# A change to a kernel

A Trainium2 kernel in raw Bass. Each change is traced through the code before it is run; then its result is given, and at the end why.

## The inputs

From the reference program:

~~~python
kernel_name = 'mk_adj_ffn_d1_adj_256_29fe9d'
_drawn_inputs = setup_inputs
def setup_inputs(seed: int = 0):
    np.random.seed(seed)
    _w = jnp.asarray
    def _rec_inputs():
        import jax
        import jax.numpy as jnp
        _gk = jax.random.key(seed)
        x = -0.0005207 + 1.001 * jax.random.normal(jax.random.fold_in(_gk, 1), (8192, 256), jnp.float32)
        _a = jax.random.bernoulli(jax.random.fold_in(_gk, 2), 0.000488281, (8192, 8192))
        adj = _a.astype(jnp.int32)
        return x, adj
    x, adj = _rec_inputs()
    def _L0_gnn_setup():
        import jax, jax.numpy as jnp
        import numpy as np
        ALPHA = 0.2
        MASK_VAL = -9000000000000000.0
        key = jax.random.key(seed)
        k1, k2, k3, k4 = jax.random.split(key, 4)
        N, Fin, Fout = (8192, 256, 256)
        h = jax.random.normal(k1, (N, Fin), dtype=jnp.float32)
        adj = jax.random.randint(k2, (N, N), 0, 2, dtype=jnp.int32)
        W = jax.random.normal(k3, (Fin, Fout), dtype=jnp.float32) * 0.06
        a = jax.random.normal(k4, (2 * Fout, 1), dtype=jnp.float32) * 0.06
        return {'h': h, 'adj': adj, 'W': W, 'a': a}
    _L0_gnn_all = _L0_gnn_setup()
    _L0_gnn_in = {k: v for k, v in _L0_gnn_all.items() if k in ('W', 'a', )}
    del _L0_gnn_all
    def _L0_ffn_setup():
        import jax, jax.numpy as jnp
        import numpy as np
        B, K, D = (512, 16, 256)
        E = 32
        H = int(D * 0.25)
        key = jax.random.key(seed)
        ks = jax.random.split(key, 7)
        d_rs = D ** (-0.5)
        h_rs = H ** (-0.5)
        x = jax.random.normal(ks[0], (B, K, D), dtype=jnp.float32)
        router_w = jax.random.uniform(ks[1], (E, D), jnp.float32, -d_rs, d_rs)
        router_b = jax.random.uniform(ks[2], (E,), jnp.float32, -d_rs, d_rs)
        W1 = jax.random.uniform(ks[3], (E, D, H), jnp.float32, -h_rs, h_rs)
        b1 = jax.random.uniform(ks[4], (E, H), jnp.float32, -h_rs, h_rs)
        W2 = jax.random.uniform(ks[5], (E, H, D), jnp.float32, -d_rs, d_rs)
        b2 = jax.random.uniform(ks[6], (E, D), jnp.float32, -d_rs, d_rs)
        return {'x': x, 'router_w': router_w, 'router_b': router_b, 'W1': W1, 'b1': b1, 'W2': W2, 'b2': b2}
    _L0_ffn_all = _L0_ffn_setup()
    _L0_ffn_in = {k: v for k, v in _L0_ffn_all.items() if k in ('router_w', 'router_b', 'W1', 'b1', 'W2', 'b2', )}
    del _L0_ffn_all
    return {
        "x": x,
        "adj": adj,
        "L0_gnn_W": _L0_gnn_in["W"],
        "L0_gnn_a": _L0_gnn_in["a"],
        "L0_ffn_router_w": _L0_ffn_in["router_w"],
        "L0_ffn_router_b": _L0_ffn_in["router_b"],
        "L0_ffn_W1": _L0_ffn_in["W1"],
        "L0_ffn_b1": _L0_ffn_in["b1"],
        "L0_ffn_W2": _L0_ffn_in["W2"],
        "L0_ffn_b2": _L0_ffn_in["b2"],
    }
def setup_inputs(seed=0):
    import zlib
    import numpy as np
    out = dict(_drawn_inputs(seed))
    spreads = {}
    factors = {'L0_ffn_b1': 6.415}
    for name, (base, spread) in spreads.items():
        noise = np.random.default_rng([zlib.crc32(name.encode()), seed]).standard_normal(out[name].shape)
        drawn = base * np.exp(spread * noise) if base else spread * noise
        out[name] = jnp.asarray(drawn.astype(out[name].dtype))
    for name, factor in factors.items():
        out[name] = (out[name] * factor).astype(out[name].dtype)
    return out
~~~

## The kernel

This version passes the check below. Parts that the changes do not touch are left out, as marked.

~~~python
import concourse.bass as bass
from concourse import mybir
from collections import namedtuple
from contextlib import ExitStack
P = 128
D = 256
DH = D // P
E = 32
H = 64
ROW = 260
Q = 4
TOP = 8
K = 16
KD = 5
KT = K - KD
GATHERS = KD + 1
RING = 12
STORES = 3
TAIL = 3
THIRDS = 3
# ... lines 21 to 23 left out
GROUP = 8
# ... lines 25 to 29 left out
Does = namedtuple("Does", "ahead search decode attend fetch prepare post place")
def gat_moe(nc, x, adj, gW, ga, rw, rb, W1, b1, W2, b2, out, table, region):
    f32, i32, u32 = mybir.dt.float32, mybir.dt.int32, mybir.dt.uint32
    bf16, f8 = mybir.dt.bfloat16, mybir.dt.float8e4
    ALU, ACT, AX = mybir.AluOpType, mybir.ActivationFunctionType, mybir.AxisListType
    N = x.shape[0]
    NS = N // P
    NG = NS // GROUP
    LAG = NG // 2
    C = N // Q
    WORDS = C // FOLD
# ... lines 41 to 43 left out
    DIGITS = (BASE ** PAIRS - 1) // (BASE - 1)
    NONE_WORD = 0.9375 - 2 * DIGITS
# ... lines 46 to 52 stand in the diff
            return ctx.enter_context(nc.sbuf_tensor(name, shape, dt))
        def ps(name, shape, dt=f32):
            return ctx.enter_context(nc.psum_tensor(name, shape, dt))
        def sem(name):
            return ctx.enter_context(nc.semaphore(name))
# ... lines 58 to 60 left out
        before = sb("before", [P, P], bf16)
# ... lines 62 to 77 left out
        minus_half = sb("minus_half", [P, GROUP])
# ... lines 79 to 97 left out
        diag = sb("diag", [P, 8, P])
# ... lines 99 to 101 left out
        s1 = sb("s1", [P, NS])
        s2 = sb("s2", [P, NS])
        raw_all = sb("raw_all", [P, THIRDS * 2 * C], i32)
# ... lines 105 to 122 left out
        slot_col = [sb(f"slot_col{i}", [P, KT]) for i in range(2)]
        slot_key = sb("slot_key", [P, 1])
        slot_pick = sb("slot_pick", [P, KT])
        slot_s = sb("slot_s", [P, KT])
        slot_p = sb("slot_p", [P, 1])
        begun = sb("begun", [P, P])
        to_slot = [sb(f"to_slot{i}", [P, P]) for i in range(2)]
        to_row = [sb(f"to_row{i}", [P, P]) for i in range(2)]
# ... lines 131 to 138 stand in the diff
        mx = sb("mx", [P, 1])
        nmx = sb("nmx", [P, 1])
# ... lines 141 to 143 left out
        table_rows_sb = [G_all[:, i * GROUP:(i + 1) * GROUP, :] for i in range(2)]
        hh = sb("hh", [P, D])
        um = sb("um", [P, D])
        ex = sb("ex", [P, D])
# ... lines 148 to 154 stand in the diff
        lmax = sb("lmax", [P, TOP])
        lidx = sb("lidx", [P, TOP], u32)
        ef = sb("ef", [P, 1])
        oh = sb("oh", [P, E], bf16)
        count = sb("count", [P, E])
        c2 = sb("c2", [P, E])
        c3 = sb("c3", [P, E])
        posf = sb("posf", [P, 1])
        posu = [sb(f"posu{i}", [P, 1], u32) for i in range(2)]
        nbi = sb("nbi", [P, E], i32)
        nbj = sb("nbj", [P, E], i32)
        cum = [sb(f"cum{i}", [P, E // 2 + E]) for i in range(3)]
        le = sb("le", [P, E])
        le2 = sb("le2", [P, E])
# ... lines 169 to 173 left out
        scores = raw_all[:, 0:N].bitcast(f32)
# ... lines 175 to 180 left out
        free = raw_all[:, N:N + 2 * C].bitcast(f32)
        xb = [free[:, i * ROW:(i + 1) * ROW] for i in range(RING)]
# ... lines 183 to 191 left out
        psO = [ps(f"psO{i}", [P, 512]) for i in range(2)]
# ... lines 193 to 218 left out
        raw_in = [sem(f"raw_in{b}") for b in range(THIRDS)]
# ... lines 220 to 230 left out
        v_slot = sem("v_slot")
        v_slot_s = sem("v_slot_s")
# ... lines 233 to 239 stand in the diff
        v_diag = sem("v_diag")
        pe_o = sem("pe_o")
        a_h = sem("a_h")
        v_post = sem("v_post")
        v_place = sem("v_place")
        a_ex = sem("a_ex")
        pl_rs2 = sem("pl_rs2")
        pe_t2 = sem("pe_t2")
        a_x2 = sem("a_x2")
# ... lines 249 to 255 stand in the diff
        d_wh = sem("d_wh")
        d_v = sem("d_v")
# ... lines 258 to 262 left out
        xb_in = [sem(f"xb_in{i}") for i in range(RING)]
# ... lines 264 to 271 left out
        y_out = [sem(f"y_out{i}") for i in range(STORES)]
# ... lines 273 to 277 left out
        def groups(eng, step):
            for g in range(NG):
                step(g, g % 2, g // 2, g > 0, g + 1 < NG)
# ... lines 281 to 298 stand in the diff
                for u in range(u0, u1):
                    step(u, u % 2, does(u), divmod(u + first, THIRDS))
            def loop(u0, u1):
                assert u0 % 2 == 0 and (u1 - u0) % 6 == 0
                with eng.Fori(0, (u1 - u0) // 6) as i:
                    for c in range(6):
                        turn, rest = divmod(u0 + first + c, THIRDS)
                        step(i * 6 + (u0 + c), c % 2, does(u0), (i * 2 + turn, rest))
            peeled(0, 4)
            loop(4, NS - LAG - 2)
            peeled(NS - LAG - 2, NS + 2)
        def half_place(strip, h):
            turn, rest = strip
            n = 2 * rest + h
            return n % THIRDS, turn * 2 + n // THIRDS
# ... lines 314 to 322 left out
        def blocks_loop(eng, stages):
            def step(i, r, turn):
                for stage, lag in stages:
                    if not isinstance(i, int) or 0 <= i - lag < BLOCKS:
                        stage(i - lag, (r - lag) % RING, turn if lag <= r else turn - 1)
            eng.wait_ge(v_plan, PLAN_STEPS)
# ... lines 329 to 336 left out
            with eng.If(steps > TURNS * RING):
                for i in range(TURNS * RING, BLOCKS + TAIL):
                    step(i, i % RING, i // RING)
# ... lines 340 to 342 left out
        def _(sp):
            sp.dma_start(w_raw[:, :, :], gW.rearrange("(h p) n -> p h n", p=P)).then_inc(w_in, 16)
            def load_group(g, par, i):
# ... lines 346 to 348 left out
                sp.dma_start(x_sb[:, bass.ds(g * GROUP, GROUP), :],
                             x[bass.ds(g * GROUP * P, GROUP * P), :].rearrange("(r p) d -> p r d", p=P)
                             ).then_inc(xg_in[par], 16)
            def load_half(t, strip, h):
                b, count = half_place(strip, h)
# ... lines 354 to 360 stand in the diff
            def group(g, par, i, behind, ahead):
                load_group(g, par, i)
                load_half(i, divmod(i, THIRDS), par)
            groups(sp, group)
            load_strip(LAG, divmod(LAG, THIRDS))
            def load_weights(part):
# ... lines 367 to 372 left out
                quarter = E // LAG
# ... lines 374 to 378 left out
            def load_pads(part):
                for e in range(part * E // LAG, (part + 1) * E // LAG):
                    at = e // 2 * SPAN + e % 2 * (SPAN - P)
                    sp.dma_start(region[at:at + P, :], pad_row[:, :]).then_inc(pad_out, 16)
            def step(u, par, do, strip):
                if do.ahead:
                    load_strip(u + LAG + 1, strip)
                if isinstance(u, int) and NS - LAG <= u < NS:
                    load_weights(u - NS + LAG)
                    load_pads(u - NS + LAG)
# ... lines 389 to 392 left out
            with sp.If(flag > 0):
                def dense(t, par):
                    with sp.Fori(0, NS) as b:
                        sp.wait_ge(d_v, t * DV_STRIP + b * DV_A + 1)
                        sp.nop(nofuse=True)
                        sp.dma_start(adj_block[:, :], adj[bass.ds(t * P, P), bass.ds(b * P, P)]).then_inc(d_in, 16)
                        sp.wait_ge(d_in, (t * NS + b) * 16 + 16)
                        sp.nop(nofuse=True)
                    with sp.Fori(0, NS) as b:
                        sp.wait_ge(d_v, t * DV_STRIP + NS * DV_A + 2 + b * 2 + 1)
                        sp.nop(nofuse=True)
                        sp.dma_start(G[0][:, 0, :], table[bass.ds(b * P, P), :]).then_inc(d_wh, 16)
# ... lines 405 to 407 left out
                    sp.nop(nofuse=True)
# ... lines 409 to 428 stand in the diff
                sp.nop(nofuse=True)
                sp.dma_start(xb[r][:, :], region[bass.ds(row, P), :]).then_inc(xb_in[r], 16)
            blocks_loop(sp, [(load_block, 0)])
        @block.gpsimd
        def _(pool):
# ... lines 434 to 436 left out
            pool.memset(minus_half[:, :], -0.5).then_inc(consts, 1)
# ... lines 438 to 467 left out
            def inverse_stds(g):
                pool.wait_ge(v_var, g + 1)
                pool.nop(nofuse=True)
                pool.tensor_tensor(rs[g % 2][:, :], ve[:, :], minus_half[:, :], ALU.pow).then_inc(pl_rs, 1)
# ... lines 472 to 474 left out
            pool.dma_start(region[NULL_ROW:NULL_ROW + P, :], pad_row[:, :]).then_inc(null_out, 16)
            last_row = pool.to_reg(N - 1)
            mean_row = pool.to_reg(N)
            last_region_row = pool.to_reg(NULL_ROW - 1)
# ... lines 479 to 501 left out
            pool.dma_start(table[N:N + 1, :], mean_sb[:, :]).then_inc(mean_out, 16)
# ... lines 503 to 506 left out
            pool.wait_ge(tab_out[1], 16 * GROUP // CHUNK * NG // 2)
# ... lines 508 to 551 stand in the diff
            flag = pool.value_load(flag_i[0:1, 0:1], min_val=0, max_val=4 * P)
# ... lines 553 to 559 stand in the diff
                pool.wait_ge(v_y, b + 1 + RING)
                pool.nop(nofuse=True)
                pool.indirect_dma_start(
                    out=out[:, :], out_offset=bass.IndirectOffsetOnAxis(ap=tok[r % STORES][:, 0:1], axis=0),
                    in_=yb[r % STORES][:, :], in_offset=None, bounds_check=last_row, oob_is_err=False
                ).then_inc(y_out[r % STORES], 16)
            steps = blocks_loop(pool, [(store_block, TAIL)])
            with pool.If(steps > TURNS * RING):
                for k in range(STORES):
                    pool.wait_ge(y_out[k], 16 * ((BLOCKS + STORES - 1 - k) // STORES))
                    pool.nop(nofuse=True)
            with pool.If(steps < TURNS * RING + 1):
                rows_out = pool.value_load(steps_i[0:1, 1:2], min_val=16, max_val=16 * BLOCKS)
                for k in range(STORES):
# ... lines 574 to 576 left out
        def _(act):
# ... lines 578 to 594 left out
            def signs(t, par, q, strip, bytes=range(2)):
                b, count = half_place(strip, q // 2)
                act.wait_ge(raw_in[b], count * 16 + 16)
# ... lines 598 to 611 left out
            def attention_sum(w, par):
                act.wait_ge(pe_o, w + 3)
                act.wait_ge(v_post, w * VP + VP + 2)
                act.activation(hh[:, :], psO[par][:, 0:D], ACT.Copy, scale=rden[par][:, 0:1]).then_inc(a_h, 1)
# ... lines 616 to 625 left out
            def count_tail(u, par):
                act.wait_ge(pe_slot, u + 1)
                act.wait_ge(v_dec, u * VD + VD)
                with nc.allow_low_precision(reason="counts of at most 11 are exact"):
                    act.activation(tail_sign[par][:, :], keys[:, bass.ds(u, 1), KD:K].rearrange("p o k -> p (o k)"), ACT.Sign,
                                   accum_out=tails[:, bass.ds(u, 1)]).then_inc(a_tail, 1)
# ... lines 632 to 637 left out
            def step(u, par, do, strip):
                if do.post:
                    attention_sum(u - 1, 1 - par)
                if do.prepare:
                    count_tail(u + 2, par)
                if do.ahead:
                    signs(u + LAG + 1, 1 - par, 0, strip)
                if do.place:
                    transposes2(u - 2)
                if do.ahead:
                    signs(u + LAG + 1, 1 - par, 1, strip)
                if do.attend:
                    softmax_exp(u)
                if do.post:
                    elu_exp(u - 1)
                if do.ahead:
                    signs(u + LAG + 1, 1 - par, 2, strip)
                    signs(u + LAG + 1, 1 - par, 3, strip)
# ... lines 656 to 658 left out
            with act.If(flag > 0):
                def dense(t, par):
                    with act.Fori(0, NS) as b:
                        act.wait_ge(d_v, t * DV_STRIP + NS * DV_A + 2 + b * 2 + 1)
                        act.activation(diag[:, 1, :], scores[:, bass.ds(b * P, P)], ACT.Exp, bias=nmx[:, 0:1],
                                       accum_out=dsum[:, bass.ds(b, 1)]).then_inc(d_a, 1)
# ... lines 665 to 686 left out
            act.wait_ge(ffn_in, 16 * (2 + 3 * LAG))
# ... lines 688 to 690 left out
        def _(v):
# ... lines 692 to 695 left out
            v.sem_inc(v_y, RING)
# ... lines 697 to 702 left out
            for q in range(Q):
                v.memset(word_no[P // 2:P, q, :], q * C / 2 / UNIT)
            v.memset(most_words[:, :], NONE_WORD).then_inc(v_const, 1)
            v.memset(pad_row[:, 0:D + 2], 0.0)
# ... lines 707 to 718 stand in the diff
                v.wait_ge(pe_w, h + 1)
                v.tensor_copy(w_t[:, h, :], psT[:, 0:D]).then_inc(v_w, 1)
            for h in range(DH):
                v.tensor_copy(w_aug[:, h, 0:D], w_raw[:, h, :]).then_inc(v_w, 1)
            def search(t, q):
                v.wait_ge(pe_fold, t * 2 + q // 2 + 5)
                if q == 0 and (not isinstance(t, int) or t):
# ... lines 726 to 741 left out
            def decode_words(t):
                at = t * VD
                v.wait_ge(v_dec, at + 3)
                v.tensor_scalar(word_i[:, :], word16[:, :], float(4 * DIGITS), float(UNIT), ALU.add, ALU.mult).then_inc(v_dec, 1)
# ... lines 746 to 751 left out
            def decode_columns(t):
                at = t * VD
                v.wait_ge(v_dec, at + 6)
                v.scalar_tensor_tensor(out=code[:, :].rearrange("p (n r) -> p n r", r=FOLD),
                                       in0=bits[:, :, FOLD:FOLD + 1].to_broadcast([P, K, FOLD]), scalar=-2.0,
                                       in1=code_base[:, :, :], op0=ALU.mult, op1=ALU.add).then_inc(v_dec, 1)
            def decode_keys(t):
                at = t * VD
                v.wait_ge(v_dec, at + 7)
                v.scalar_tensor_tensor(out=key[:, :].rearrange("p (n r) -> p n r", r=FOLD), in0=bits[:, :, 0:FOLD], scalar=0.0,
                                       in1=code[:, :].rearrange("p (n r) -> p n r", r=FOLD),
                                       op0=ALU.is_gt, op1=ALU.mult).then_inc(v_dec, 1)
# ... lines 764 to 778 left out
            def decode_keep(t):
                at = t * VD
                v.wait_ge(v_dec, at + 11)
                v.tensor_copy(keys[:, bass.ds(t, 1), :], key16[:, :].unsqueeze(1)).then_inc(v_dec, 1)
            def x_rows(s):
                return x_sb[:, bass.ds(s, 1), :].rearrange("p o d -> p (o d)")
            def group_stats(g, par, i, r):
# ... lines 786 to 788 left out
                v.bn_stats(st[:, r, :], x_rows(g * GROUP + r)).then_inc(v_st, 1)
# ... lines 790 to 796 left out
            def table_rows(g, par, i, r):
# ... lines 798 to 804 left out
                v.tensor_scalar(table_rows_sb[par][:, r, 0:D + 2], psW[r % 2][:, 0:D + 2], rs[par][:, r:r + 1], None,
                                ALU.mult).then_inc(v_wh, 1)
                if r == GROUP - 1:
                    v.wait_ge(v_wh, g * GROUP + GROUP + 2)
                    v.tensor_copy(s2[:, bass.ds(g * GROUP, GROUP)], table_rows_sb[par][:, :, D])
                    v.tensor_copy(s1[:, bass.ds(g * GROUP, GROUP)], table_rows_sb[par][:, :, D + 1]).then_inc(v_s, 1)
            def prepare(g, par, i, behind, ahead):
# ... lines 812 to 847 left out
            for h in range(DH):
                v.wait_ge(pe_w, DH + 2)
                v.scalar_tensor_tensor(out=w_aug[:, h, :], in0=psW[1][:, 0:D + 2], scalar=-1.0 / D, in1=w_aug[:, h, :],
                                       op0=ALU.mult, op1=ALU.add).then_inc(v_w, 1)
# ... lines 852 to 854 left out
            for k in range(2):
                v.tensor_scalar(word_no[0:P // 2, :, k * half:(k + 1) * half],
                                slot_no[0:P // 2, 0:half].unsqueeze(1).to_broadcast([P // 2, Q, half]),
                                float(k * half), 1.0 / UNIT, ALU.add, ALU.mult).then_inc(v_fold_w, 1)
# ... lines 859 to 865 left out
            v.tensor_scalar(mean_sb[:, 0:D + 1], psL[0:1, 0:D + 1], 1.0 / N, None, ALU.mult).then_inc(v_wh, 1)
            v.wait_ge(rb_in, 16)
            v.wait_ge(v_s, NG)
            def indices(u, par):
                v.wait_ge(v_dec, u * VD + VD)
                v.tensor_scalar(idx[par][:, 0:KD], keys[:, bass.ds(u, 1), 0:KD].rearrange("p o k -> p (o k)"), -1.0, float(N),
                                ALU.mult, ALU.add).then_inc(v_idx, 1)
            def slots_of_rows(u, par):
# ... lines 874 to 878 left out
                if not isinstance(u, int) or u >= 2:
                    v.wait_ge(pe_slot_p, u - 1)
                v.scalar_tensor_tensor(out=to_slot[par][:, :], in0=slot_no[:, :], scalar=tail_row[par][:, KT + 1:KT + 2],
                                       in1=begun[:, :], op0=ALU.is_lt, op1=ALU.mult).then_inc(v_to_slot, 1)
            def rows_of_slots(u, par):
# ... lines 884 to 887 left out
                v.scalar_tensor_tensor(out=slot_col[par][:, :], in0=tail_no[:, :], scalar=slot_row[par][:, KT:KT + 1],
# ... lines 889 to 892 left out
                v.tensor_tensor_reduce(out=slot_pick[:, :], in0=slot_row[par][:, 0:KT], in1=slot_col[par][:, :], scale=1.0,
# ... lines 894 to 910 stand in the diff
                                       op0=ALU.add, op1=ALU.add).then_inc(v_sm, 1)
                v.wait_ge(v_sm, at + 3)
                v.scalar_tensor_tensor(out=ee[:, :], in0=sc[:, :], scalar=ALPHA, in1=sc[:, :],
                                       op0=ALU.mult, op1=ALU.max).then_inc(v_sm, 1)
                v.wait_ge(v_sm, at + 4)
                v.tensor_reduce(nmx[:, :], ee[:, :], AX.X, ALU.max, negate=True).then_inc(v_sm, 1)
            def row_weights(u, par):
                v.wait_ge(a_p, u + 1)
                v.reciprocal(rden[par][:, :], den[:, :])
                v.wait_ge(pe_o, u + 2)
                v.nop(nofuse=True)
                v.tensor_tensor(diag[:, 0:KD, :], ident[:, :].unsqueeze(1).to_broadcast([P, KD, P]),
                                pr[:, 0:KD].unsqueeze(2).to_broadcast([P, KD, P]), ALU.mult).then_inc(v_diag, 1)
            def slot_weights(u, par):
                v.wait_ge(pe_slot_p, u + 1)
                v.tensor_tensor_reduce(out=slot_pick[:, :], in0=psW[1][:, 0:KT], in1=slot_col[par][:, :], scale=1.0,
                                       scalar=0.0, op0=ALU.mult, op1=ALU.add, accum_out=slot_p[:, :]).then_inc(v_diag, 1)
                v.wait_ge(v_diag, 3 * u + 2)
                v.tensor_scalar(diag[:, KD, :], to_row[par][:, :], slot_p[:, 0:1], None, ALU.mult).then_inc(v_diag, 1)
# ... lines 930 to 936 left out
            def post_x1(w, par, rows, stored=None):
                v.wait_ge(v_post, w * VP + 2 * VP + 2)
                if stored is not None:
                    v.wait_ge(sc_out[par], stored)
                v.tensor_tensor(x1[par][:, 0:D], el[:, :], rows, ALU.add).then_inc(v_post, 1)
            def post_stats(w, par):
                v.wait_ge(v_post, w * VP + 2 * VP + 3)
                v.bn_stats(st2[:, :], x1[par][:, 0:D]).then_inc(v_post, 1)
            def post_mean(w, par):
                v.wait_ge(v_post, w * VP + 2 * VP + 4)
                v.nop(nofuse=True)
                v.bn_aggr(x1[par][:, D:D + 2], st2[:, :]).then_inc(v_post, 1)
            def post_variance(w, par, strip):
                v.wait_ge(v_post, w * VP + 2 * VP + 5)
                v.tensor_scalar(ve2[:, :], x1[par][:, D + 1:D + 2], EPS, None, ALU.add).then_inc(v_post, 1)
                v.tensor_copy(x1[par][:, D + 2:D + 3], token_no[:, bass.ds(strip, 1)]).then_inc(v_post, 1)
            def post_norm(w, par):
                v.wait_ge(pl_rs2, w + 1)
                v.tensor_scalar(xn2[:, :], x1[par][:, 0:D], x1[par][:, D:D + 1], x1[par][:, D + 1:D + 2],
                                ALU.subtract, ALU.mult).then_inc(v_post, 1)
# ... lines 957 to 970 left out
            def place_one_hot(w):
                v.wait_ge(v_place, w * VE + VE + 4)
                v.scalar_tensor_tensor(out=oh[:, :], in0=expert_no[:, :], scalar=ef[:, 0:1], in1=direction[:, :],
                                       op0=ALU.is_equal, op1=ALU.mult).then_inc(v_place, 1)
# ... lines 975 to 978 left out
            def place_pick(w):
                v.wait_ge(v_place, w * VE + VE + 7)
                v.tensor_tensor_reduce(out=c3[:, :], in0=c2[:, :], in1=oh[:, :], scale=1.0, scalar=0.0,
                                       op0=ALU.mult, op1=ALU.add, accum_out=posf[:, :]).then_inc(v_place, 1)
            def place_position(w, par):
                v.wait_ge(v_place, w * VE + VE + 8)
                v.scalar_tensor_tensor(out=posu[par][:, :], in0=posf[:, :], scalar=-1.0, in1=posf[:, :],
# ... lines 986 to 991 stand in the diff
                post_min(w)
                post_elu(w)
                v.wait_ge(xr_in[par], loaded)
                post_x1(w, par, xr[par], stored)
                post_stats(w, par)
                post_mean(w, par)
                post_variance(w, par, strip)
                post_norm(w, par)
                place_logits(w)
                place_best(w)
                place_argmax(w)
                place_expert(w)
                place_one_hot(w)
                place_ranks(w)
                place_pick(w)
                place_position(w, par)
# ... lines 1008 to 1018 left out
                                       op0=ALU.is_gt, op1=ALU.add).then_inc(v_flag, 1)
            def half_up(u, par):
# ... lines 1021 to 1033 stand in the diff
                    search(t - 1, 3)
                    merge_first(t - 1)
# ... lines 1036 to 1042 stand in the diff
                if do.post:
                    post_min(w)
# ... lines 1045 to 1047 left out
                if do.attend:
                    row_weights(u, par)
                if do.post:
                    post_elu(w)
# ... lines 1052 to 1072 stand in the diff
                    decode_keep(t - 1)
                if do.prepare:
                    slots_of_rows(u + 2, par)
                if do.place:
                    place_logits(y)
                    place_best(y)
                    place_argmax(y)
# ... lines 1080 to 1086 stand in the diff
                    place_position(y, par)
                if isinstance(u, int) and u == NS - 1:
                    flag_parts()
                if isinstance(u, int) and u == NS:
                    flag_sum()
            rounds(v, step)
# ... lines 1093 to 1098 left out
            def make_plan(done):
# ... lines 1100 to 1103 left out
                v.wait_ge(v_plan, planned(v.tensor_tensor(tokens[:, :], tokens[:, :], direction[:, :], ALU.mult)))
# ... lines 1105 to 1119 left out
                v.wait_ge(v_plan, planned(v.tensor_scalar(plan[:, 2:3], plan[:, 1:2], part_no[:, 0:1], -float(P), ALU.subtract, ALU.mult)))
# ... lines 1121 to 1127 left out
                v.wait_ge(v_plan, planned(v.tensor_scalar(plan[:, 5:6], plan[:, 0:1], float(E), float(NULL_ROW), ALU.is_ge, ALU.mult)))
                v.wait_ge(v_plan, planned(v.tensor_tensor(plan[:, 2:3], plan[:, 2:3], plan[:, 3:4], ALU.mult)))
# ... lines 1130 to 1132 left out
                v.wait_ge(v_plan, planned(v.tensor_scalar(steps_f[:, 0:1], sums[src][0:1, E - 1:E], float(TAIL), None, ALU.add)))
                v.wait_ge(v_plan, planned(v.tensor_scalar(turn_of[:, :], expert_no[0:1, :], float(RING), steps_f[:, 0:1],
# ... lines 1135 to 1137 left out
                v.wait_ge(v_plan, planned(v.tensor_scalar(steps_i[:, 1:2], steps_f[:, 1:2], 16.0 * RING / STORES,
                                                          -16.0 * TAIL / STORES, ALU.mult, ALU.add)))
                v.wait_ge(pe_plan, done + 1)
# ... lines 1141 to 1146 left out
            with v.If(flag > 0):
# ... lines 1148 to 1150 left out
                def dense(t, par):
                    A = t * DV_STRIP + 1
                    with v.Fori(0, NS) as b:
                        at = A + b * DV_A
                        v.tensor_scalar(diag[:, 0, :], ident[:, :], s2[:, bass.ds(b, 1)], None, ALU.mult).then_inc(d_v, 1)
                        v.wait_ge(d_in, (t * NS + b) * 16 + 16)
                        v.tensor_scalar(diag[:, 2, :], adj_block[:, :], 0.0, None, ALU.is_gt).then_inc(d_v, 1)
                        v.wait_ge(d_v, at + 2)
                        v.wait_ge(d_pe, t * 3 * NS + b + 1)
                        v.tensor_scalar(diag[:, 3, :], psC[:, 0:P], s1[:, bass.ds(t, 1)], None, ALU.add).then_inc(d_v, 1)
                        v.tensor_scalar(diag[:, 4, :], diag[:, 2, :], -1.0, -MASK_VAL, ALU.add, ALU.mult).then_inc(d_v, 1)
                        v.wait_ge(d_v, at + 4)
                        v.scalar_tensor_tensor(out=diag[:, 5, :], in0=diag[:, 3, :], scalar=ALPHA, in1=diag[:, 3, :],
                                               op0=ALU.mult, op1=ALU.max).then_inc(d_v, 1)
                        v.wait_ge(d_v, at + 5)
                        v.tensor_tensor(diag[:, 6, :], diag[:, 5, :], diag[:, 2, :], ALU.mult).then_inc(d_v, 1)
                        v.wait_ge(d_v, at + 6)
                        v.tensor_tensor(scores[:, bass.ds(b * P, P)], diag[:, 6, :], diag[:, 4, :], ALU.add).then_inc(d_v, 1)
# ... lines 1169 to 1172 left out
                    v.tensor_scalar(nmx[:, :], mx[:, :], -1.0, None, ALU.mult)
                    v.memset(dacc[:, :], 0.0).then_inc(d_v, 1)
                    with v.Fori(0, NS) as b:
                        v.wait_ge(d_pe, t * 3 * NS + NS + b * 2 + 1)
                        v.tensor_copy(diag[:, 7, :], psT[:, 0:P]).then_inc(d_v, 1)
                        v.wait_ge(d_pe, t * 3 * NS + NS + b * 2 + 2)
                        v.tensor_tensor(dacc[:, :], dacc[:, :], psO[0][:, 0:D], ALU.add).then_inc(d_v, 1)
                    v.wait_ge(d_v, at + 2 + 2 * NS)
# ... lines 1181 to 1187 stand in the diff
                v.wait_ge(xb_in[r], turn * 16 + 16)
                if not isinstance(b, int) or b >= 2:
                    v.wait_ge(pe_xb, b - 1)
                v.tensor_scalar(xnb[r % 2][:, :], xb[r][:, 0:D], xb[r][:, D:D + 1], xb[r][:, D + 1:D + 2],
                                ALU.subtract, ALU.mult).then_inc(v_xb, 1)
            def block_rows(b, r, turn):
                v.wait_ge(pe_y, b + 1)
                if not isinstance(b, int) or b >= STORES:
                    v.wait_ge(y_out[r % STORES], turn * (16 * RING // STORES) + r // STORES * 16)
                v.tensor_copy(tok[r % STORES][:, :], xb[r][:, D + 2:D + 3])
                v.scalar_tensor_tensor(out=yb[r % STORES][:, :], in0=psO[r % 2][:, 0:D], scalar=0.0, in1=xb[r][:, 0:D],
# ... lines 1199 to 1201 left out
        def _(pe):
            pe.sem_inc(pe_xT, 2)
            pe.sem_inc(pe_wh, 2)
            pe.sem_inc(pe_o, 2)
# ... lines 1206 to 1289 left out
            def tail_ends(u):
# ... lines 1291 to 1294 left out
                pe.matmul(psW[0][:, D:D + 1], before[:, :], tails[:, bass.ds(u, 1)], start=True, stop=True)
                pe.matmul(psW[0][:, D + 1:D + 2], upto[:, :], tails[:, bass.ds(u, 1)], start=True, stop=True).then_inc(pe_ends, 1)
# ... lines 1297 to 1302 left out
            def tail_scores(u, par):
                pe.wait_ge(v_slot_s, u + 1)
                if not isinstance(u, int) or u:
                    pe.wait_ge(v_diag, u * 3 - 1)
                pe.nop(nofuse=True)
                pe.matmul(psW[1][:, 0:KT], to_row[par][:, :], slot_s[:, :], start=True, stop=True).then_inc(pe_row_s, 1)
            def tail_weights(u, par):
# ... lines 1310 to 1323 stand in the diff
                pe.nop(nofuse=True)
                for h in range(DH):
# ... lines 1326 to 1345 left out
                pe.matmul(psW[0][0:1, P:P + NS], ones_b[:, 0:1], tails[:, :], start=True, stop=True).then_inc(pe_flag, 1)
# ... lines 1347 to 1353 stand in the diff
                    tail_ends(u + 2)
                if do.search:
                    fold(u + LAG, par, 0)
                if do.ahead:
                    keep_busy(u, par, 2)
                if do.attend:
                    tail_weights(u, par)
# ... lines 1361 to 1367 stand in the diff
                    fold(u + LAG, par, 1)
                if do.prepare:
                    tail_slots(u + 2, par)
                if do.place:
                    ranks(u - 2)
                if do.post:
                    post_transposes(u - 1)
                if do.ahead:
                    keep_busy(u + 1, 1 - par, 9)
                if isinstance(u, int) and u == NS:
                    flag_counts()
            rounds(pe, step)
            def plan_rows(done):
                pe.wait_ge(v_plan, done * PLAN_STEPS + PLAN_ROWS)
# ... lines 1382 to 1388 left out
            with pe.If(flag > 0):
                def dense(t, par):
                    with pe.Fori(0, NS) as b:
                        pe.wait_ge(d_v, t * DV_STRIP + 1 + b * DV_A + 1)
                        pe.matmul(psC[:, 0:P], ones_f[:, :], diag[:, 0, :], start=True, stop=True).then_inc(d_pe, 1)
                    with pe.Fori(0, NS) as b:
                        pe.wait_ge(d_a, t * NS + b + 1)
                        pe.transpose(psT[:, 0:P], diag[:, 1, :], ident[:, :]).then_inc(d_pe, 1)
                        pe.wait_ge(d_v, t * DV_STRIP + 1 + NS * DV_A + 2 + 2 * b + 1)
                        pe.wait_ge(d_wh, (t * NS + b) * 16 + 16)
                        pe.matmul(psO[0][:, 0:D], diag[:, 7, :], G[0][:, 0, 0:D], start=True, stop=True).then_inc(d_pe, 1)
# ... lines 1400 to 1416 left out
            def block_output(b, r, turn):
                e = pe.value_load(plan_i[0:1, bass.ds(b + P, 1)], min_val=0, max_val=E - 1)
                pe.wait_ge(a_hT, b + 1)
                pe.wait_ge(v_y, b + RING - 1)
# ... lines 1421 to 1423 left out
            pe.wait_ge(ffn_in, 16 * (2 + 3 * LAG))
# ... lines 1425 to 1427 left out
def kernel(**inputs):
# ... lines 1429 to 1437 left out
    N = arrays["in_x"].shape[0]
# ... lines 1439 to 1443 left out
~~~

## The check

Each version is built for the chip and then run in the instruction-level simulator with its race detector on. The run must end, and the outputs must be finite and agree with the reference within bounds. A version can fail by a data race, a semaphore race, a deadlock, NaN or inf, wrong values, a read of memory that it has not written, or a refusal by the build. The simulator fills memory that was never written with NaN and refuses most reads of bytes that still belong to an earlier tile.

## Change 1, to the kernel above

~~~diff
--- before.py
+++ after.py
@@ -46,7 +46,7 @@
     SPAN = N + 2 * P
     BLOCKS = NS + E - 1
     NULL_ROW = E // 2 * SPAN
-    assert RING % STORES == 0 and RING % 2 == 0 and TAIL % STORES == 0 and 2 * GROUP >= GROUP + GATHERS and BLOCKS // RING <= E and LAG % 2 == 0 and NS % (2 * GROUP) == 0 and NS >= LAG + 4 and 3 * RING <= BLOCKS <= P
+    assert RING % STORES == 0 and RING % 2 == 0 and TAIL % STORES == 0 and THIRDS * GATHERS >= 2 * GROUP and BLOCKS // RING <= E and LAG % 2 == 0 and NS % (2 * GROUP) == 0 and NS >= LAG + 4 and 3 * RING <= BLOCKS <= P
     ctx = ExitStack()
     with ctx:
         def sb(name, shape, dt=f32):
@@ -131,8 +131,8 @@
         most_tail = sb("most_tail", [1, 1])
         most_words = sb("most_words", [P, Q])
         idx = [sb(f"idx{i}", [P, GATHERS], u32) for i in range(2)]
-        G_all = sb("G_all", [P, 2 * GROUP, ROW])
-        G = [G_all[:, i * GROUP:i * GROUP + GATHERS, :] for i in range(2)]
+        G_all = sb("G_all", [P, THIRDS * GATHERS, ROW])
+        G = [G_all[:, i * GATHERS:(i + 1) * GATHERS, :] for i in range(THIRDS)]
         sc = sb("sc", [P, K])
         pen = sb("pen", [P, K])
         ee = sb("ee", [P, K])
@@ -148,7 +148,7 @@
         el = sb("el", [P, D])
         st2 = sb("st2", [P, 6])
         ve2 = sb("ve2", [P, 1])
-        x1 = [sb(f"x1{i}", [P, ROW]) for i in range(2)]
+        x1 = [sb(f"x1{i}", [P, ROW]) for i in range(THIRDS)]
         xn2 = sb("xn2", [P, D])
         xT2 = sb("xT2", [P, DH, P])
         lg = sb("lg", [P, E])
@@ -233,7 +233,7 @@
         v_tail_idx = sem("v_tail_idx")
         pe_row_s = sem("pe_row_s")
         pe_slot_p = sem("pe_slot_p")
-        gat = [sem(f"gat{i}") for i in range(2)]
+        gat = [sem(f"gat{i}") for i in range(THIRDS)]
         null_out = sem("null_out")
         v_sm = sem("v_sm")
         a_p = sem("a_p")
@@ -249,7 +249,7 @@
         pe_lg = sem("pe_lg")
         pe_cum = sem("pe_cum")
         xr_in = [sem(f"xr_in{i}") for i in range(2)]
-        sc_out = [sem(f"sc_out{i}") for i in range(2)]
+        sc_out = [sem(f"sc_out{i}") for i in range(THIRDS)]
         v_flag = sem("v_flag")
         pe_flag = sem("pe_flag")
         d_in = sem("d_in")
@@ -281,18 +281,24 @@
         def does(u):
             return Does(ahead=u + LAG + 1 < NS, search=u + LAG < NS, decode=u + LAG - 1 < NS, attend=u < NS, fetch=u + 1 < NS, prepare=u + 2 < NS,
                         post=1 <= u < NS + 1, place=2 <= u < NS + 2)
+        def third(slot, d):
+            turn, rest = slot
+            return turn + (rest + d) // THIRDS, (rest + d) % THIRDS
+        def strips_of_third(k):
+            return (NS + THIRDS - 1 - k) // THIRDS
         def rounds(eng, step):
             def peeled(u0, u1):
                 for u in range(u0, u1):
-                    step(u, u % 2, does(u))
+                    step(u, u % 2, divmod(u, THIRDS), does(u))
             def loop(u0, u1):
-                if u1 > u0:
-                    with eng.Fori(u0 // 2, u1 // 2) as i:
-                        for par in range(2):
-                            step(i * 2 + par, par, does(u0))
+                assert u0 % 2 == 0 and (u1 - u0) % 6 == 0
+                with eng.Fori(0, (u1 - u0) // 6) as i:
+                    for c in range(6):
+                        turn, rest = divmod(u0 + c, THIRDS)
+                        step(i * 6 + (u0 + c), c % 2, (i * 2 + turn, rest), does(u0))
             peeled(0, 4)
             loop(4, NS - LAG - 2)
-            peeled(max(4, NS - LAG - 2), NS + 2)
+            peeled(NS - LAG - 2, NS + 2)
         def rounds_of_six(eng, step):
             first = LAG + 1
             def peeled(u0, u1):
@@ -354,7 +360,7 @@
                 if not isinstance(t, int) or t or h:
                     sp.wait_ge(a_sg, t * Q + 2 * h)
                     sp.nop(nofuse=True)
-                sp.dma_start(raw_all[:, b * 2 * C:(b + 1) * 2 * C], adj[bass.ds(t * P, P), h * 2 * C:(h + 1) * 2 * C]).then_inc(raw_in[b], 16)
+                sp.dma_start(raw_all[:, b * 2 * C:(b + 1) * 2 * C], adj[bass.ds(t * P, P), h * 2 * C:(h + 1) * 2 * C], max_dma_last_dim=4096).then_inc(raw_in[b], 16)
             def load_strip(t, strip):
                 for h in range(2):
                     load_half(t, strip, h)
@@ -409,20 +415,18 @@
                     sp.dma_start(xr[par], x[bass.ds(t * P, P), :]).then_inc(xr_in[par], 16)
                 dense_strips(sp, dense)
                 sp.wait_ge(v_plan, 2 * PLAN_STEPS)
-                sp.wait_ge(sc_out[0], 16 * NS)
-                sp.nop(nofuse=True)
-                sp.wait_ge(sc_out[1], 16 * NS)
-                sp.nop(nofuse=True)
+                for par in range(2):
+                    sp.wait_ge(sc_out[par], 16 * strips_of_third(par) + 8 * NS)
+                    sp.nop(nofuse=True)
             sp.wait_ge(v_plan, PLAN_STEPS)
             sp.nop(nofuse=True)
             sp.wait_ge(pad_out, 16 * E)
             sp.nop(nofuse=True)
             sp.wait_ge(null_out, 16)
             sp.nop(nofuse=True)
-            sp.wait_ge(sc_out[0], 8 * NS)
-            sp.nop(nofuse=True)
-            sp.wait_ge(sc_out[1], 8 * NS)
-            sp.nop(nofuse=True)
+            for k in range(THIRDS):
+                sp.wait_ge(sc_out[k], 16 * strips_of_third(k))
+                sp.nop(nofuse=True)
             def load_block(b, r, turn):
                 row = sp.value_load(plan_i[0:1, bass.ds(b, 1)], min_val=0, max_val=NULL_ROW)
                 sp.wait_ge(v_y, b + 1)
@@ -508,44 +512,46 @@
             pool.nop(nofuse=True)
             pool.wait_ge(mean_out, 16)
             pool.nop(nofuse=True)
-            def gather(par, k0, k1, done):
+            def gather(buf, par, k0, k1):
                 for k in range(k0, k1):
                     pool.indirect_dma_start(
-                        out=G[par][:, k, :], out_offset=None, in_=table[:, :],
+                        out=G[buf][:, k, :], out_offset=None, in_=table[:, :],
                         in_offset=bass.IndirectOffsetOnAxis(ap=idx[par][:, k:k + 1], axis=0),
-                        bounds_check=mean_row if k == 0 else last_row, oob_is_err=False).then_inc(done[par], 16)
-            def gather_waits(u, par):
+                        bounds_check=mean_row if k == 0 else last_row, oob_is_err=False).then_inc(gat[buf], 16)
+            def gather_edges(u, par, buf):
                 pool.wait_ge(v_idx, u + 1)
                 pool.nop(nofuse=True)
-                pool.wait_ge(pe_o, u + 1)
+                if not isinstance(u, int) or u >= THIRDS:
+                    pool.wait_ge(pe_o, u)
+                    pool.nop(nofuse=True)
+                gather(buf, par, 0, KD)
+            def gather_tail(u, par, buf):
+                pool.wait_ge(v_tail_idx, u + 1)
                 pool.nop(nofuse=True)
-            def inverse_std(w, par):
+                gather(buf, par, KD, GATHERS)
+            def inverse_std(w, buf):
                 pool.wait_ge(v_post, w * VP + 2 * VP + 6)
                 pool.nop(nofuse=True)
-                pool.tensor_tensor(x1[par][:, D + 1:D + 2], ve2[:, :], minus_half[:, 0:1], ALU.pow).then_inc(pl_rs2, 1)
-            def scatter(w, par):
+                pool.tensor_tensor(x1[buf][:, D + 1:D + 2], ve2[:, :], minus_half[:, 0:1], ALU.pow).then_inc(pl_rs2, 1)
+            def scatter(w, par, buf):
                 pool.wait_ge(v_place, w * VE + VE + VE)
                 pool.nop(nofuse=True)
                 pool.indirect_dma_start(
                     out=region[:, :], out_offset=bass.IndirectOffsetOnAxis(ap=posu[par][:, 0:1], axis=0),
-                    in_=x1[par][:, :], in_offset=None, bounds_check=last_region_row, oob_is_err=False
-                ).then_inc(sc_out[par], 16)
-            def gather_tail(u, par):
-                pool.wait_ge(v_tail_idx, u + 1)
-                pool.nop(nofuse=True)
-                gather(par, KD, GATHERS, gat)
-            gather_waits(0, 0)
-            gather(0, 0, KD, gat)
-            gather_tail(0, 0)
-            def step(u, par, do):
+                    in_=x1[buf][:, :], in_offset=None, bounds_check=last_region_row, oob_is_err=False
+                ).then_inc(sc_out[buf], 16)
+            gather_edges(0, 0, 0)
+            gather_tail(0, 0, 0)
+            gather_edges(1, 1, 1)
+            def step(u, par, slot, do):
                 if do.fetch:
-                    gather_waits(u + 1, 1 - par)
-                    gather(1 - par, 0, KD, gat)
-                    gather_tail(u + 1, 1 - par)
+                    gather_tail(u + 1, 1 - par, third(slot, 1)[1])
+                if do.prepare:
+                    gather_edges(u + 2, par, third(slot, 2)[1])
                 if do.post:
-                    inverse_std(u - 1, 1 - par)
+                    inverse_std(u - 1, third(slot, -1)[1])
                 if do.place:
-                    scatter(u - 2, par)
+                    scatter(u - 2, par, third(slot, -2)[1])
             rounds(pool, step)
             pool.wait_ge(v_flag, 6)
             pool.nop(nofuse=True)
@@ -553,7 +559,7 @@
             with pool.If(flag > 0):
                 def dense(t, par):
                     inverse_std(t + NS, par)
-                    scatter(t + NS, par)
+                    scatter(t + NS, par, par)
                 dense_strips(pool, dense)
                 pool.wait_ge(v_plan, 2 * PLAN_STEPS)
             def store_block(b, r, turn):
@@ -707,12 +713,14 @@
             v.memset(pad_row[:, D + 2:ROW], NO_TOKEN)
             v.memset(pen[:, :], 0.0)
             v.memset(row_total[:, :], 0.0)
-            v.memset(G_all[:, :, D + 2:ROW], 0.0)
+            v.memset(G_all[:, 0:2 * GROUP, D + 2:ROW], 0.0)
+            v.memset(G_all[:, 2 * GROUP:THIRDS * GATHERS, :], 0.0)
             for i in range(3):
                 v.memset(cum[i][:, :], 0.0)
             v.memset(mean_sb[:, :], 0.0)
+            for k in range(THIRDS):
+                v.memset(x1[k][:, :], 0.0)
             for par in range(2):
-                v.memset(x1[par][:, :], 0.0)
                 v.memset(w1_b[par][:, :], 0.0)
             v.memset(slot_s[:, :], 0.0).then_inc(v_const, 1)
             for h in range(DH):
@@ -894,17 +902,18 @@
                                        scalar=0.0, op0=ALU.mult, op1=ALU.add, accum_out=slot_key[:, :]).then_inc(v_slot, 1)
                 v.wait_ge(v_slot, at + 4)
                 v.tensor_scalar(idx[par][:, KD:KD + 1], slot_key[:, :], -1.0, float(N), ALU.mult, ALU.add).then_inc(v_tail_idx, 1)
-            def slot_scores(u, par, i16):
-                v.wait_ge(gat[par], i16)
+            def slot_scores(u, par, slot):
+                turn, buf = slot
+                v.wait_ge(gat[buf], turn * (16 * GATHERS) + 16 * GATHERS)
                 v.wait_ge(pe_row_s, u)
-                v.tensor_scalar(slot_s[:, :], slot_col[par][:, :], G[par][:, KD, D:D + 1], None, ALU.mult).then_inc(v_slot_s, 1)
+                v.tensor_scalar(slot_s[:, :], slot_col[par][:, :], G[buf][:, KD, D:D + 1], None, ALU.mult).then_inc(v_slot_s, 1)
             def penalties(u):
                 v.tensor_scalar(pen[:, 1:K], keys[:, bass.ds(u, 1), 1:K].rearrange("p o k -> p (o k)"), 0.0,
                                 MASK_VAL / ALPHA, ALU.is_equal, ALU.mult).then_inc(v_sm, 1)
-            def softmax(u, par):
+            def softmax(u, buf):
                 at = u * VS
                 v.wait_ge(v_sm, at + 1)
-                v.scalar_tensor_tensor(out=sc[:, 0:KD], in0=G[par][:, 0:KD, D], scalar=s1[:, bass.ds(u, 1)], in1=pen[:, 0:KD],
+                v.scalar_tensor_tensor(out=sc[:, 0:KD], in0=G[buf][:, 0:KD, D], scalar=s1[:, bass.ds(u, 1)], in1=pen[:, 0:KD],
                                        op0=ALU.add, op1=ALU.add).then_inc(v_sm, 1)
                 v.wait_ge(pe_row_s, u + 1)
                 v.scalar_tensor_tensor(out=sc[:, KD:K], in0=psW[1][:, 0:KT], scalar=s1[:, bass.ds(u, 1)], in1=pen[:, KD:K],
@@ -986,6 +995,7 @@
                                        op0=ALU.mult, op1=ALU.max).then_inc(v_place, 1)
             slots_of_rows(0, 0)
             indices(0, 0)
+            indices(1, 1)
             rows_of_slots(0, 0)
             slots_of_rows(1, 1)
             def post_all(w, par, loaded, stored, strip):
@@ -1021,13 +1031,16 @@
                 return (u - par) * 8 + 16
             def half_done(w, par):
                 return (w - par) * 8
-            def step(u, par, do):
+            def step(u, par, slot, do):
                 t, w, y = u + LAG, u - 1, u - 2
+                reused, buf = third(slot, -1)
                 if do.fetch:
-                    indices(u + 1, 1 - par)
                     rows_of_slots(u + 1, 1 - par)
                 if do.attend:
-                    slot_scores(u, par, half_up(u, par) * GATHERS)
+                    slot_scores(u, par, slot)
+                if do.prepare:
+                    indices(u + 2, par)
+                if do.attend:
                     penalties(u)
                 if do.decode:
                     search(t - 1, 2)
@@ -1036,7 +1049,7 @@
                     merge_rest(t - 1)
                     merge_second(t - 1)
                 if do.attend:
-                    softmax(u, par)
+                    softmax(u, slot[1])
                 if do.decode:
                     decode_words(t - 1)
                     decode_bits(t - 1)
@@ -1052,21 +1065,21 @@
                 if do.decode:
                     decode_first(t - 1)
                 if do.post:
-                    post_x1(w, 1 - par, x_rows(w), None if isinstance(w, int) and w < 2 else half_done(w, 1 - par))
+                    post_x1(w, buf, x_rows(w), None if isinstance(w, int) and w < THIRDS else reused * 16)
                 if do.attend:
                     slot_weights(u, par)
                 if do.decode:
                     decode_rest(t - 1)
                 if do.post:
-                    post_stats(w, 1 - par)
+                    post_stats(w, buf)
                 if do.decode:
                     decode_second(t - 1)
                 if do.post:
-                    post_mean(w, 1 - par)
+                    post_mean(w, buf)
                 if do.search:
                     search(t, 0)
                 if do.post:
-                    post_variance(w, 1 - par, w)
+                    post_variance(w, buf, w)
                 if do.search:
                     search(t, 1)
                 if do.decode:
@@ -1080,7 +1093,7 @@
                     place_expert(y)
                     place_one_hot(y)
                 if do.post:
-                    post_norm(w, 1 - par)
+                    post_norm(w, buf)
                 if do.place:
                     place_ranks(y)
                     place_pick(y)
@@ -1181,7 +1194,7 @@
                     v.tensor_reduce(den[:, :], dsum[:, :], AX.X, ALU.add)
                     v.drain()
                     v.reciprocal(rden[0][:, :], den[:, :]).then_inc(d_v, 1)
-                    post_all(t + NS, par, half_up(t, par), half_done(t, par) + 8 * NS, t)
+                    post_all(t + NS, par, half_up(t, par), half_done(t, par) + 16 * strips_of_third(par), t)
                 dense_strips(v, dense)
                 make_plan(1)
             def block_norm(b, r, turn):
@@ -1310,14 +1323,14 @@
                 pe.wait_ge(a_p, u + 1)
                 pe.nop(nofuse=True)
                 pe.matmul(psW[1][:, 0:KT], to_slot[par][:, :], pr[:, KD:K], start=True, stop=True).then_inc(pe_slot_p, 1)
-            def weighted_sum(u, par):
+            def weighted_sum(u, par, buf):
                 pe.wait_ge(v_diag, 3 * u + 1)
                 pe.wait_ge(a_h, u + 1)
                 pe.nop(nofuse=True)
                 for k in range(KD):
-                    pe.matmul(psO[par][:, 0:D], diag[:, k, :], G[par][:, k, 0:D], start=(k == 0), stop=False)
+                    pe.matmul(psO[par][:, 0:D], diag[:, k, :], G[buf][:, k, 0:D], start=(k == 0), stop=False)
                 pe.wait_ge(v_diag, 3 * u + 3)
-                pe.matmul(psO[par][:, 0:D], diag[:, KD, :], G[par][:, KD, 0:D], start=False, stop=True).then_inc(pe_o, 1)
+                pe.matmul(psO[par][:, 0:D], diag[:, KD, :], G[buf][:, KD, 0:D], start=False, stop=True).then_inc(pe_o, 1)
             def post_transposes(w):
                 pe.wait_ge(v_post, w * VP + 2 * VP + 8)
                 pe.wait_ge(a_x2, w + 1)
@@ -1347,7 +1360,7 @@
             for u in range(2):
                 tail_ends(u)
                 tail_slots(u, u)
-            def step(u, par, do):
+            def step(u, par, slot, do):
                 if do.attend:
                     tail_scores(u, par)
                 if do.prepare:
@@ -1361,7 +1374,7 @@
                 if do.ahead:
                     keep_busy(u, par, 4)
                 if do.attend:
-                    weighted_sum(u, par)
+                    weighted_sum(u, par, slot[1])
                 if do.place:
                     logits(u - 2)
                 if do.search:
~~~

### Trace

1. The diff, hunk by hunk.
- Assert: now THIRDS*GATHERS = 18 >= 16.
- `G_all` 16 to 18 rows; `G` two windows to three of 6 rows. `x1` two to three; `gat`, `sc_out` two to three semaphores.
- `rounds`: unroll by six, passes `slot = divmod(u, 3)`.
- SP: `max_dma_last_dim=4096` on the adjacency load; final `sc_out` waits per third.
- Pool: gathers split into edges (two strips ahead) and tail (one ahead); `scatter` takes `par` for `posu` and `buf` for `x1`.
- Vector: memsets of rows 16-17 and `x1[2]`; `indices` moved; `gat` and `sc_out` thresholds recomputed.
- Dense path: base of `sc_out` changed.
- PE: `G[buf]` in `weighted_sum`.

2. Constants: N = 8192, NS = 64, NG = 8, LAG = 4. The loop is (4, 58), 54 trips, 54 % 6 = 0. At i = 0, c = 0: u = 4, par 0, slot (1, 1). At i = 8, c = 5: u = 57, par 1, divmod(9, 3) = (3, 0) gives slot (19, 0), and 57 = 19*3. Peeled trips run 0..3 and 58..65. Vector, PE and Pool take the new `step` signature. SP and Activation take `strip` last, as the other loop gives it. Indices close.

3. Memory. Added: 2*260*4 = 2080 B in `G_all` and 1040 B in `x1`, 3120 B per partition. The full total cannot be formed. The load's rows are 2*C = 4096 int32 elements, equal to the new limit; the Trainium skill does not say how the builder treats that argument. The destination and the +16 are unchanged.

4. Who writes `G[2]` = rows 12..17 before a read? Rows 12-15 get the table rows and the padding memset; 16-17 get a whole memset. A gather skipped by `bounds_check` leaves finite bytes. `table_rows_sb` still covers rows 0-15, and Pool's table waits precede its first gather. `x1[2]` is zeroed before use. Closed by `v.memset(G_all[:, 2 * GROUP:THIRDS * GATHERS, :], 0.0)` and the `x1` loop.

5. Can an edge gather overwrite a live `G`? Strip u reuses the buffer of u-3. `pe_o` starts at 2 and `weighted_sum(u-3)` makes it u. `pool.wait_ge(pe_o, u)` is exactly that: strip 3 waits 3, strip 30 waits 30. Vector's reads of column D precede that PE sum through `v_diag`. Strips 0, 1, 2 are first uses. The tail gather of a strip follows its edges on Pool, so it inherits the wait.

6. `gat` thresholds: strip u adds 6*16 = 96 to `gat[u%3]`. Strip 0 waits 96, strip 3 waits 192, strip 63 (21, 0) waits 2112 = 22*96. The next edges on that buffer need `pe_o` after this strip's sum, so partial counts cannot mix.

7. `idx` still has two buffers although edges run two ahead. `indices(u+2, par)` rewrites columns 0..4 that gathers of u read. `slot_scores(u)` precedes it and waits for all six gathers of u. Column KD for u+1 is rewritten at step u, after step u-1 waited on strip u-1. Both close. `indices(2)` at step 0 needs strip 2 decoded; step 0 decodes t-1 = 3 next, and `decode_words` works from `t * VD`, so strips 0..2 stand before it.

8. Deadlock? Pool's prologue waits `v_idx` 1, `v_tail_idx` 1, `v_idx` 2. Vector issues `indices(0)`, `indices(1)`, then `rows_of_slots(0)`, with no wait on Pool's gathers. At step u Pool's `gather_edges(u+2)` waits `v_idx` u+3, which Vector reaches after `slot_scores(u)`, whose gathers were issued by Pool step u-1. It also waits `pe_o` u+2, from `weighted_sum(u-1)`. No cycle is seen.

9. `x1` reuse: post of w waits `sc_out[w%3] >= 16*(w//3)`. For w = 3 this is 16, scatter 0; for w = 30, 160, scatters 0..27; for w = 63, 336, scatters 0..60. Each is the scatter of w-3, the last reader of that buffer. It closes for `x1`.

10. `posu` stayed at two buffers. `scatter(y)` reads `posu[y%2]` as offsets, and `place_position(y)` overwrites what `scatter(y-2)` read. What orders them? Formerly `post_x1(w)` waited for scatter w-2; now for scatter w-3. At step u, w = u-1, so `post_x1` waits scatter u-4 = y-2 before `place_position(y)` in the same step. Step 4: w = 3 waits scatter 0, then `posu[0]` is rewritten. Step 30: w = 29 waits scatter 26, y = 28. Step 64: w = 63 waits scatter 60, y = 62. These close.

11. Step 65: `post` is `1 <= u < NS + 1`, false at 65, while `place` holds. Vector writes `posu[1]` for y = 63. Its last reader is `scatter(61)`. Vector's last `sc_out` waits were step 63 (w = 62: 320 on `sc_out[2]`, up to scatter 59) and step 64 (scatter 60). Scatter 61 is on `sc_out[1]`, needing 21*16 = 336; the last wait there was w = 61, 320, up to scatter 58. In the old code step 64's post of 63 waited for scatter 61, so this edge was removed.

12. Does another chain cover it? Pool issues `scatter(61)` in step 63, then `inverse_std(63)` in step 64, and Vector waits `pl_rs2` 64. That proves issue only. The Trainium skill's page "DMA: Bandwidth & Descriptors" says the ordering available to a kernel author is the full completion semaphore. No gathers run after step 62 (`fetch` false), so no later Pool DMA is waited for by Vector either. `place_position` shows only its `v_place` wait. Lines inside the place helpers are partly left out; as unchanged lines they could hold no new-count wait that the diff shows. If the offsets are consumed when Pool generates descriptors, the `pl_rs2` chain would cover the read; the printed lines do not settle how the detector dates it.

13. The end: `strips_of_third` gives 22, 21, 21, sum 64, matching scatters 0,3..63 and the rest. Dense adds 8*NS = 512 to `sc_out[0]` and `[1]`, and its waits add the base 16*22 or 16*21 to (t-par)*8. PE's `G[buf]` reads follow `v_diag`, which follows the `gat` wait. These close.

14. Weighing: the three-way rotation of `G`, `x1`, `gat` and `sc_out` is consistent, and NaN, hang and wrong count find no support. The one fault is the last strip's write of `posu[1]` against scatter 61's offset read, with no completion wait between them. It exists on every schedule if the offset read belongs to the DMA, and vanishes if it belongs to Pool's issue. The forecast leans to a data race, with real room for a pass.

Verdict before the run: it fails with a data race (chance of passing: 45 in 100).

### Result

The version failed with a data race.

~~~text
RaceCondition: Single-core race (core 0)
WRITE(posu1) without proper synchronization with prior op READ(posu1) that updates sc_out1 to 336, but this WRITE only waited on sc_out1 >= 320.
Prior Instruction I-1915 :  PL DMACopy out=[dt.float32@regions_set:[[260, 135296], [1, 260]]] in=[dt.float32@x11_set:[[260, 128], [1, 260]], dt.uint32@posu1_set:[[1, 128], [1, 1]], R[Pool_val_135167_1243]] queue=qPoolDynamic mode=Copy oob_is_err=False cce_op=AluOpType.bypass single_packet=False ant_dge_precooked=False  update:S[sc_out1]+=16
Current Instruction I-7361 : DVE TensorScalarPtr wait:S[v_place]>=584 out=[dt.uint32@posu1_set:[[1, 128], [1, 1]]] in=[dt.float32@posf_set:[[1, 128], [1, 1]], -1, dt.float32@posf_set:[[1, 128], [1, 1]]] op0=AluOpType.mult reverse0=False op1=AluOpType.max reverse1=False apply_transpose=False is_tensor_scalar_addr=False is_scalar_tensor_tensor=True is_tensor_tensor_scan=False negate_second_output=False  update:S[v_place]++1
~~~

## Trying a fix

Step 11 found this fault: the message's READ of `posu1` is `scatter(61)`, raising `sc_out1` to 336; the WRITE is `place_position(63)` after only 320. In dense strip 0, `posu[0]` was read by `scatter(62)` on `sc_out[2]`, and of the `sc_out` semaphores only `sc_out[0]` is awaited, up to `scatter(63)`; the fix awaits `sc_out[2]` as well.

~~~diff
--- before.py
+++ after.py
@@ -1098,4 +1098,7 @@
                     place_ranks(y)
                     place_pick(y)
+                    if isinstance(u, int) and u == NS + 1:
+                        v.wait_ge(sc_out[(y - 2) % THIRDS], 16 * ((y - 2) // THIRDS + 1))
+                        v.nop(nofuse=True)
                     place_position(y, par)
                 if isinstance(u, int) and u == NS - 1:
@@ -1162,4 +1165,6 @@
                 v.tensor_copy(count[:, :], region_base[:, :])
                 v.engine_nop().then_inc(d_v, 1)
+                v.wait_ge(sc_out[(NS - 2) % THIRDS], 16 * ((NS - 2) // THIRDS + 1))
+                v.nop(nofuse=True)
                 def dense(t, par):
                     A = t * DV_STRIP + 1
~~~

At step 65 the wait is `sc_out[1] >= 336`, which counts `scatter(61)`; before the dense strips it is `sc_out[2] >= 336`, which counts `scatter(62)`. Pool issues both without needing anything Vector does later, so no cycle arises, and no later increment can enter either count unordered. No space is added. The write for strip 63 was the last main-path `posu` write, so most earlier accesses have already passed; the end phase could still hide another fault. Chance of passing: 90 in 100.

The patched version passed the check.

The run confirms the wait on scatter 61 before strip 63's write; it is a cure, and the patched version was not run on a chip. The patch keeps the three-way rotation. It gives up the overlap of strip 63's `place_position` with scatter 61 and, where the dense branch is taken, that of Vector's dense work with scatter 62. The dense wait on `sc_out[2]` was not tested alone, so that hunk rests on counting, and whether the run entered that branch is not shown.

## Why change 1 failed

The deciding rule, from the message: the read of the offset tile lasts until the DMA's completion increment. The passing kernel protected it through `post_x1(63)`, which waited for `half_done(63, 1)` = 496 = 31*16 on the semaphore shared by the odd strips. The DMA page names the completion semaphore as the ordering available. Whether the `pl_rs2` chain would protect a chip is unclear, and not run.

The trace in hindsight. The forecast was right, and for the reported cause. Step 11 decided it, and recounted, its numbers hold.

Step 12's doubt is settled for the checker: it dates the offset read by the completion increment, so `pl_rs2` 64 gives no cover. The chip side stays open. Step 12 also guessed about left-out lines in the place helpers; the message counts no later wait there. Step 4 rests on Pool's table waits, partly left out.

Step 13 checks the dense strips for the new `sc_out` bases, which serve `x1`. It does not follow `posu[0]` from scatter 62 into dense strip 0, where the semaphore of scatter 62 is `sc_out[2]`; the patched version adds that wait. No message reports the dense write of `posu[0]`. Step 3's question about `max_dma_last_dim=4096` is answered only in that the build got through with it and the patched version passed.

To carry over. When a buffer and its completion semaphore rotate over more slots, list every other operand of the same DMA, its offset tile included, and check each reuse against the new counts. Include the peeled last steps, where the stage that carried the wait is already off, and any later branch that reuses the same tiles.
